# Splitting the Wq/Wk load, transpose and per-head product prologue into two head groups, with matching reordering on all engines

A Trainium2 kernel in raw Bass, reviewed for correctness before it was run.

## The reference

~~~python
import numpy as np
import jax
import jax.numpy as jnp
def _softmax(x, axis=-1):
    return jax.nn.softmax(x, axis=axis)
def _gelu(x):
    return jax.nn.gelu(x, approximate=True)
def _silu(x):
    return jax.nn.silu(x)
def _sigmoid(x):
    return jax.nn.sigmoid(x)
def _layernorm(x, axis=-1, eps=1e-05):
    m = jnp.mean(x, axis=axis, keepdims=True)
    v = jnp.var(x, axis=axis, keepdims=True)
    return (x - m) / jnp.sqrt(v + eps)
def _scatter_add(tgt, idx, src, axis=0):
    return tgt.at[idx].add(src)
def _segment_sum(src, seg, n):
    return jax.ops.segment_sum(src, seg, n)
kernel_name = 'mk_sandwich_d1_jaxref_r8_7156fe'
def setup_inputs(seed: int=0):
    np.random.seed(seed)
    _w = jnp.asarray
    def _L0_attn_setup():
        import jax, jax.numpy as jnp
        import numpy as np
        N_EMBD = 128
        N_HEAD = 16
        HEAD_SIZE = 64
        LN_EPS = 0.001
        key = jax.random.key(seed)
        ks = jax.random.split(key, 7)
        B, S, D, H, E = (4, 256, N_EMBD, N_HEAD, HEAD_SIZE)
        x = jax.random.normal(ks[0], (B, S, D), dtype=jnp.float32)
        scale = 1.0 / np.sqrt(D)
        Wq = jax.random.normal(ks[1], (H, D, E), dtype=jnp.float32) * scale
        Wk = jax.random.normal(ks[2], (H, D, E), dtype=jnp.float32) * scale
        Wv = jax.random.normal(ks[3], (H, D, E), dtype=jnp.float32) * scale
        Wo = jax.random.normal(ks[4], (H * E, D), dtype=jnp.float32) * scale
        gamma = jnp.ones((D,), dtype=jnp.float32)
        beta = jnp.zeros((D,), dtype=jnp.float32)
        return {'x': x, 'Wq': Wq, 'Wk': Wk, 'Wv': Wv, 'Wo': Wo, 'gamma': gamma, 'beta': beta}
    _L0_attn_in = _L0_attn_setup()
    def _L0_ffn_setup():
        import jax, jax.numpy as jnp
        import numpy as np
        S, B, H, F, E, K = (256, 4, 128, 512, 8, 2)
        key = jax.random.key(seed)
        k1, k2, k3, k4 = jax.random.split(key, 4)
        scale_h = 1.0 / np.sqrt(H)
        scale_f = 1.0 / np.sqrt(F)
        return {'x': jax.random.normal(k1, (S, B, H), dtype=jnp.float32), 'router_w': jax.random.normal(k2, (H, E), dtype=jnp.float32) * scale_h, 'w1': jax.random.normal(k3, (E, H, F), dtype=jnp.float32) * scale_h, 'w2': jax.random.normal(k4, (E, F, H), dtype=jnp.float32) * scale_f}
    _L0_ffn_in = _L0_ffn_setup()
    _d = {'L0_attn_x': _L0_attn_in['x'], 'L0_attn_Wq': _L0_attn_in['Wq'], 'L0_attn_Wk': _L0_attn_in['Wk'], 'L0_attn_Wv': _L0_attn_in['Wv'], 'L0_attn_Wo': _L0_attn_in['Wo'], 'L0_attn_gamma': _L0_attn_in['gamma'], 'L0_attn_beta': _L0_attn_in['beta'], 'L0_ffn_router_w': _L0_ffn_in['router_w'], 'L0_ffn_w1': _L0_ffn_in['w1'], 'L0_ffn_w2': _L0_ffn_in['w2']}
    _x0 = _d['L0_attn_x']
    _d['L0_attn_x'] = jax.random.normal(jax.random.fold_in(jax.random.key(seed), 1), (16, 256, 128), dtype=_x0.dtype)
    del _x0
    return _d
def reference(L0_attn_x, L0_attn_Wq, L0_attn_Wk, L0_attn_Wv, L0_attn_Wo, L0_attn_gamma, L0_attn_beta, L0_ffn_router_w, L0_ffn_w1, L0_ffn_w2):
    def _L0_attn_ref(x, Wq, Wk, Wv, Wo, gamma, beta):
        import jax, jax.numpy as jnp
        import numpy as np
        N_EMBD = 128
        N_HEAD = 16
        HEAD_SIZE = 64
        LN_EPS = 0.001
        B, S, D = x.shape
        H, _, E = Wq.shape
        q = jnp.einsum('bsd,hde->bhse', x, Wq)
        k = jnp.einsum('bsd,hde->bhse', x, Wk)
        v = jnp.einsum('bsd,hde->bhse', x, Wv)
        scores = jnp.einsum('bhse,bhte->bhst', q, k)
        causal = jnp.tril(jnp.ones((S, S), dtype=bool))
        scores = jnp.where(causal, scores / jnp.sqrt(jnp.float32(E)), jnp.float32(-jnp.inf))
        attn = jax.nn.softmax(scores, axis=-1)
        out = jnp.einsum('bhst,bhte->bhse', attn, v)
        heads = out.transpose(0, 2, 1, 3).reshape(B, S, H * E)
        y = x + heads @ Wo
        mu = jnp.mean(y, axis=-1, keepdims=True)
        var = jnp.mean(jnp.square(y - mu), axis=-1, keepdims=True)
        y = (y - mu) * jax.lax.rsqrt(var + LN_EPS) * gamma + beta
        return y
    def _L0_ffn_ref(x, router_w, w1, w2):
        import jax, jax.numpy as jnp
        import numpy as np
        S, B, H, F, E, K = (256, 4, 128, 512, 8, 2)
        s, b, h = x.shape
        xt = x.reshape(-1, h)
        logits = xt @ router_w
        probs = jax.nn.softmax(logits, axis=-1)
        top_p, top_i = jax.lax.top_k(probs, K)
        out = jnp.zeros_like(xt)
        for e in range(E):
            gate_e = jnp.sum(jnp.where(top_i == e, top_p, 0.0), axis=-1)
            hidden = jax.nn.gelu(xt @ w1[e], approximate=True)
            out = out + gate_e[:, None] * (hidden @ w2[e])
        return out.reshape(s, b, h)
    x = L0_attn_x
    x = x + _layernorm(_L0_attn_ref(_layernorm(x, axis=-1), L0_attn_Wq, L0_attn_Wk, L0_attn_Wv, L0_attn_Wo, L0_attn_gamma, L0_attn_beta), axis=-1)
    x = x + _layernorm(_L0_ffn_ref(_layernorm(x, axis=-1), L0_ffn_router_w, L0_ffn_w1, L0_ffn_w2), axis=-1)
    return x
_drawn_inputs = setup_inputs
def setup_inputs(seed=0):
    import zlib
    import numpy as np
    out = dict(_drawn_inputs(seed))
    spreads = {'L0_attn_gamma': (1.0, 0.2), 'L0_attn_beta': (0.0, 0.1)}
    factors = {}
    for name, (base, spread) in spreads.items():
        noise = np.random.default_rng([zlib.crc32(name.encode()), seed]).standard_normal(out[name].shape)
        drawn = base * np.exp(spread * noise) if base else spread * noise
        out[name] = jnp.asarray(drawn.astype(out[name].dtype))
    for name, factor in factors.items():
        out[name] = (out[name] * factor).astype(out[name].dtype)
    return out
~~~

## The kernel before

This version passed the check below.

Parts that the change does not touch are left out, as marked.

~~~python
from contextlib import ExitStack
import concourse.bass as bass
from concourse import mybir
ALU = mybir.AluOpType
ACT = mybir.ActivationFunctionType
F32 = mybir.dt.float32
F32R = mybir.dt.float32r
BF16 = mybir.dt.bfloat16
U32 = mybir.dt.uint32
I32 = mybir.dt.int32
AX_X = mybir.AxisListType.X
P = 128
LN_EPS = 1e-5
ATT_EPS = 1e-3
MASKED = -3.0e38
def sandwich_kernel(nc, x, wq, wk, wv, wo, gamma, beta, router_w, w1, w2, out):
    B, S, D = x.shape
    H, _, E = wq.shape
    NE, _, F = w1.shape
    T = S // P
    NP = H // 2
    NF = F // P
    NT = B * T
    GT = 4
    NG = NT // GT
    N = NT * P
    K = 2
    CAP = N + P
    TILES = K * NT + NE
    RING = 8
    EARLY = 3 * RING
    LATE = TILES - EARLY
    assert EARLY <= K * T * (B - 3) - NE
    REC = D + 4
    C_ID, C_GATE = D, D + 1
    SPARE = NE + TILES - K * NT
    assert (D, E, T, NP, F) == (P, P // 2, 2, 8, 512) and NT % GT == 0 and TILES % RING == 0
    x_tiles = x.rearrange("b (t p) d -> b p t d", p=P)
    sent = nc.dram_tensor("sent_rows", ((NE + 1) * CAP, REC), F32, kind="Internal").ap()
    back = nc.dram_tensor("expert_rows", (K * N + SPARE * P, D), F32, kind="Internal").ap()
    back_groups = back[0:K * N, :].rearrange("(r g k p) d -> r g p k d", r=K, k=GT, p=P)
    out_groups = out.rearrange("b (t p) d -> p (b t) d", p=P).rearrange("p (g k) d -> g p k d", k=GT)
    with ExitStack() as ctx:
        def sb(name, shape, dt=F32):
            return ctx.enter_context(nc.sbuf_tensor(name, shape, dt))
        def bank(name):
            return ctx.enter_context(nc.psum_tensor(name, [P, 512], F32))
        sems = {}
        def sem(name):
            if name not in sems:
                sems[name] = ctx.enter_context(nc.semaphore(name))
# ... lines 52 to 159 left out
        y_out = sb("y_out", [P, 2, GT, D])
        S1 = [bank("S1a"), bank("S1b")]
        S0, PT0, PT1, O, M, A = (bank(n) for n in ("S0", "PT0", "PT1", "O", "M", "A"))
        y_mm, y_sb = sem("y_mm"), sem("y_sb")
        s1_mm, s0_mm = sem("s1_mm"), sem("s0_mm")
        mx1, mx0, ex1, ex0 = sem("mx1"), sem("mx0"), sem("ex1"), sem("ex0")
        rc, nrm = sem("rc"), sem("nrm")
        t0_mm, t1_mm = sem("t0_mm"), sem("t1_mm")
        pt0_sb, pt1_sb = sem("pt0_sb"), sem("pt1_sb")
        pv_mm, o_sb = sem("pv_mm"), sem("o_sb")
        got_ld = [sem(f"got_ld{k}") for k in range(RING)]
        back_st = [sem(f"back_st{k}") for k in range(RING)]
        zz_ld = [sem(f"zz_ld{k}") for k in range(4)]
        out_st = [sem(f"out_st{k}") for k in range(2)]
        v_mm, v_done = sem("v_mm"), sem("v_done")
        y_h, y_lo = sem("y_h"), sem("y_lo")
        block = ctx.enter_context(nc.Block())
        up_bank, out_bank, rows_bank = (S1[0], S1[1]), (O, A), S0
        sum_bank = (S1[0], S1[1], S0, PT0)
        m_banks = ((PT1, O), (A, PT0))
        def m_part(m, g, i):
            return m[:, 8 * g + i:8 * g + 8:2, :]
        LAG = 2
        def over_batches(body):
            def run(eng):
                for b in range(LAG + 1):
                    body(b)
                with eng.Fori(LAG + 1, B - 1) as b:
                    body(b)
                for b in range(B - 1, B + LAG):
                    body(b)
            return run
        def there(b, back=0):
            return not isinstance(b, int) or 0 <= b - back < B
        def is_last(b):
            return isinstance(b, int) and b == B - 1
        def at(b, n, size):
            return slice(b * n, b * n + size) if isinstance(b, int) else bass.ds(b * n, size)
        @block.sync
        def _(sp):
            sp.dma_start(x_in[:], x_tiles[0]).then_inc(sem("x_in_ld"), 16)
            sp.dma_start(wq_in, wq.rearrange("h d e -> d h e")).then_inc(sem("wq_ld"), 16)
            sp.dma_start(wk_in, wk.rearrange("h d e -> d h e")).then_inc(sem("wk_ld"), 16)
            sp.dma_start(wv_in[:].rearrange("p (h e) -> p h e", h=H),
                         wv.rearrange("h d e -> d h e")).then_inc(sem("wv_ld"), 16)
            sp.dma_start(wo_sb[:], wo.rearrange("(c p) d -> p c d", p=P)).then_inc(sem("wo_ld"), 16)
            for t in range(T):
                sp.dma_start(gamma_t[:, t, :], gamma.rearrange("(a d) -> a d", a=1).broadcast_to([P, D]))\
                    .then_inc(sem("gb_ld"), 16)
                sp.dma_start(beta_t[:, t, :], beta.rearrange("(a d) -> a d", a=1).broadcast_to([P, D]))\
                    .then_inc(sem("gb_ld"), 16)
            sp.dma_start(rw_sb[:], router_w).then_inc(sem("ffn_ld"), 16)
            sp.dma_start(w1_in[:], w1.rearrange("e d f -> d e f")).then_inc(sem("w1_ld"), 16)
            for e in range(NE):
                sp.dma_start(w2_sb[:, e], w2[e].rearrange("(c p) d -> p c d", p=P)).then_inc(sem("ffn_ld"), 16)
# ... lines 215 to 229 left out
            def load_tiles(it, first):
                rows = table_values(row_of[0:1, at(it, RING, RING)], NE * CAP + (SPARE - NE) * P,
                                    "a tile's rows are in its expert's region or the spare tiles after the last")
                for k in range(RING):
                    if not first:
                        sp.wait_ge(back_st[k], 16 * it)
                    sp.dma_start(got[:, k, :], sent[bass.ds(rows[k], P), :]).then_inc(got_ld[k], 16)
            def batch_and_early(b):
                if isinstance(b, int) and b == B:
                    sp.wait_ge(sem("early_ok"), 1)
                    sp.wait_ge(sem("sent_st"), 16 * K * T * (B - 3))
                    load_tiles(0, True)
                batch(b)
            over_batches(batch_and_early)(sp)
# ... lines 244 to 267 left out
                    sp.wait_ge(sem("y_out_done"), g - 1)
                    sp.dma_start(out_groups[g - 2], y_out[:, g % 2]).then_inc(out_st[g % 2], 16)
            for k in range(2):
                sp.wait_ge(out_st[k], 16 * (NG // 2))
        @block.tensor
        def _(pe):
            mm = nc.tensor.matmul
            def x_transpose(b):
                pe.wait_ge(sem("xn_done"), b + 1)
                for t in range(T):
                    last = nc.tensor.transpose(M[:, t * P:(t + 1) * P], xn[:, t, :], ident[:])
                last.then_inc(sem("xt_mm"), 1)
            pe.wait_ge(sem("ident_ok"), 1)
            x_transpose(0)
            for src, loaded, banks in ((wq_in, "wq_ld", (S1[0], S1[1])), (wk_in, "wk_ld", (S0, PT0))):
                pe.wait_ge(sem(loaded), 16)
                for c in range(NP):
                    last = nc.tensor.transpose(banks[c // 4][:, (c % 4) * P:(c % 4 + 1) * P],
                                               src[:, 2 * c:2 * c + 2, :].rearrange("p h e -> p (h e)"), ident[:])
                last.then_inc(sem("wT_mm"), 1)
            pe.wait_ge(sem("wT_sb"), 2)
            for h in range(H):
                r = E * (h % 2)
                last = mm(m_banks[h // 8][h % 2][:, (h % 8 // 2) * P:(h % 8 // 2 + 1) * P],
                          wqT[r:r + E, h // 2, :], wkT[r:r + E, h // 2, :], start=True, stop=True)
                if h % 8 == 7:
                    last.then_inc(sem("m_mm"), 1)
            def product3(dst, a_hi, a_lo, b_hi, b_lo, start=True):
                mm(dst, a_hi, b_hi, start=start, stop=False, skip_group_check=True)
                mm(dst, a_hi, b_lo, start=False, stop=False, skip_group_check=True)
                return mm(dst, a_lo, b_hi, start=False, stop=True, skip_group_check=True)
            def y_proj(c):
                for k in range(2):
                    h = 2 * c + k
                    last = product3(M[:, k * S:(k + 1) * S], m_hi[:, h, :], m_lo[:, h, :],
                                    xt_hi[:], xt_lo[:], start=(k == 0))
                last.then_inc(y_mm, 1)
            def v_proj(t, half_of_heads):
                cols = slice(half_of_heads * 512, half_of_heads * 512 + 512)
                ts = slice(t * P, (t + 1) * P)
                product3(M[:, :], xt_hi[:, ts], xt_lo[:, ts], wv_hi[:, cols], wv_lo[:, cols]).then_inc(v_mm, 1)
            def scores(c):
                bk = S1[c % 2]
                for k in range(2):
                    product3(bk[:, k * S:(k + 1) * S], yq_hi[:, k, :], yq_lo[:, k, :], xs_hi[:], xs_lo[:],
                             start=(k == 0))
                for k in range(2):
                    last = mm(bk[:, k * S + P:(k + 1) * S], ident_bf[:], mask[:], start=False, stop=True,
                              skip_group_check=True)
                last.then_inc(s1_mm, 1)
            def scores0():
                for k in range(2):
                    mm(S0[:, k * P:(k + 1) * P], yq[:, k, 0:P], xt[:], start=(k == 0), stop=False,
                       skip_group_check=True)
                for k in range(2):
                    last = mm(S0[:, k * P:(k + 1) * P], ident_bf[:], mask[:], start=False, stop=True,
                              skip_group_check=True)
                last.then_inc(s0_mm, 1)
            def pv(c):
                for t, src, cols in ((0, pT0, slice(0, S)), (1, pT1, slice(P, S))):
                    for k in range(2):
                        h = 2 * c + k
                        last = mm(O[k * E:(k + 1) * E, cols], v_sb[:, t, h * E:(h + 1) * E], src[:, k, :],
                                  start=(t == 0), stop=(t == 1), skip_group_check=True)
                last.then_inc(pv_mm, 1)
            def w_o(c):
                for t in range(T):
                    last = mm(A[:, t * D:(t + 1) * D], hT[:, t * P:(t + 1) * P], wo_sb[:, c, :],
                              start=(c == 0 and t == 0), stop=(c == NP - 1), skip_group_check=True)
                if c == NP - 1:
                    last.then_inc(sem("wo_mm"), 1)
            def p_transpose(par):
                for k in range(2):
                    nc.tensor.transpose(PT0[:, k * S:k * S + P], prob[:, par, k, 0:P], ident[:])
                    last = nc.tensor.transpose(PT0[:, k * S + P:(k + 1) * S], prob[:, par, k, P:2 * P], ident[:])
                last.then_inc(t0_mm, 1)
                for k in range(2):
                    last = nc.tensor.transpose(PT1[:, k * P:(k + 1) * P], prob[:, par, k, 2 * P:3 * P], ident[:])
                last.then_inc(t1_mm, 1)
            pe.wait_ge(sem("xt_st"), 1)
            pe.wait_ge(sem("xt_split"), 1)
            pe.wait_ge(sem("m_split"), 2)
            y_proj(0)
            pe.wait_ge(sem("wv_ok"), 1)
            pe.wait_ge(y_sb, 1)
            v_proj(0, 0)
            pe.wait_ge(sem("xt_ok"), 1)
            pe.wait_ge(sem("mask_ok"), 1)
            scores0()
            pe.wait_ge(y_lo, 1)
            pe.wait_ge(sem("xs_ok"), 1)
            scores(0)
            pe.wait_ge(v_done, 1)
            v_proj(1, 0)
            pe.wait_ge(sem("m_split"), 4)
            pe.wait_ge(v_done, 2)
            y_proj(1)
            pe.wait_ge(sem("wo_ld"), 16)
            def batch(b):
                for j in range(NP):
                    p = NP * b + j
                    first = isinstance(b, int) and b == 0
                    nxt = there(b) if j < NP - 1 else there(b, -1)
                    nxt2 = there(b) if j < NP - 2 else there(b, -1)
                    last1 = there(b, 1) if j < 1 else there(b)
                    last2 = there(b, 1) if j < 2 else there(b)
                    if nxt and there(b):
                        pe.wait_ge(y_sb, p + 2)
                        if j == NP - 1:
                            pe.wait_ge(sem("xt_ok"), b + 2)
                        pe.wait_ge(ex0, p + 1)
# ... lines 379 to 469 left out
            def rows_T(n, k, it, first):
                pe.wait_ge(got_ld[k], 16 * (it + 1))
                if not first:
                    pe.wait_ge(sem("g_split"), n)
                nc.tensor.transpose(rows_bank[:, 0:P], got[:, k, 0:D], ident[:]).then_inc(sem("gT_mm"), 1)
            def up(n, k, e, first):
                pe.wait_ge(sem("g_split"), n + 1)
# ... lines 477 to 539 left out
            for g in range(NG):
# ... lines 541 to 543 left out
                for r in range(K):
                    last = mm(sum_bank[g % 4][:], ident[:], zz[:, g % 4, r].rearrange("p t d -> p (t d)"),
                              start=(r == 0), stop=(r == K - 1))
                last.then_inc(sem("z_sum"), 1)
        @block.vector
        def _(dve):
            v = nc.vector
            def stats(kind, src, tiles, done):
                for t in range(tiles):
                    last = v.bn_stats(stat[kind][:, t, :], src[:, t, :])
                return last
            def moments(kind, tiles):
                for t in range(tiles):
                    last = v.bn_aggr(mv[kind][:, t, :], stat[kind][:, t, :])
                return last
            def normalise(kind, dst, src, tiles):
                for t in range(tiles):
                    last = v.tensor_scalar(dst[:, t, :], src[:, t, :], mv[kind][:, t, 0:1], rstd[kind][:, t:t + 1],
                                           ALU.subtract, ALU.mult)
                return last
            def layer_stats(kind, src, tiles, n):
                stats(kind, src, tiles, n)
                dve.drain()
                moments(kind, tiles).then_inc(sem(f"mv_{kind}"), 1)
            dve.wait_ge(sem("x_in_ld"), 16)
            layer_stats("x", x_in, T, 1)
# ... lines 570 to 572 left out
            def x_split(b):
                dve.wait_ge(sem("xt_st"), b + 1)
                v.tensor_copy(xt_hi[:], xt_st[:]).then_inc(sem("xt_h"), 1)
                dve.wait_ge(sem("xt_h"), b + 1)
                v.tensor_tensor(xt_lo[:], xt_st[:], xt_hi[:].bitcast(F32), ALU.subtract).then_inc(sem("xt_split"), 1)
            def y_low(p):
                dve.wait_ge(y_h, p + 1)
                v.tensor_tensor(yq_lo[:], yq[:, :, P:S], yq_hi[:].bitcast(F32), ALU.subtract).then_inc(y_lo, 1)
            def maxima0(p, par):
                dve.wait_ge(s0_mm, p + 1)
                v.tensor_reduce(nmax[:, par, 2:4], S0[:, 0:2 * P].rearrange("p (k t) -> p k t", k=2), AX_X, ALU.max,
                                negate=True).then_inc(mx0, 1)
            def maxima1(p, par):
                dve.wait_ge(s1_mm, p + 1)
                v.tensor_reduce(nmax[:, par, 0:2], S1[par][:].rearrange("p (k t) -> p k t", k=2), AX_X, ALU.max,
                                negate=True).then_inc(mx1, 1)
            dve.wait_ge(sem("rstd_x"), 1)
            normalise("x", xn, x_in, T).then_inc(sem("xn_done"), 1)
            x_split(0)
            dve.wait_ge(sem("xt_split"), 1)
            xs_copy()
            dve.wait_ge(sem("wT_mm"), 2)
            v.tensor_copy(wkT[:, 0:4, :], S0[:].rearrange("p (c d) -> p c d", c=4))
            v.tensor_copy(wkT[:, 4:8, :], PT0[:].rearrange("p (c d) -> p c d", c=4)).then_inc(sem("wT_sb"), 1)
            dve.wait_ge(sem("wv_ld"), 16)
            v.tensor_copy(wv_hi[:], wv_in[:]).then_inc(sem("wv_h"), 1)
            dve.wait_ge(sem("wv_h"), 1)
            v.tensor_tensor(wv_lo[:], wv_in[:], wv_hi[:].bitcast(F32), ALU.subtract).then_inc(sem("wv_ok"), 1)
            for n in range(4):
                g, i = n // 2, n % 2
                dve.wait_ge(sem("m_h"), n + 1)
                v.scalar_tensor_tensor(m_part(m_lo, g, i), m_banks[g][i][:].rearrange("p (c d) -> p c d", c=4),
                                       float(E) ** -0.5, m_part(m_hi, g, i).bitcast(F32), ALU.mult,
                                       ALU.subtract).then_inc(sem("m_split"), 1)
            y_low(0)
            maxima0(0, 0)
            maxima1(0, 0)
            y_low(1)
            def batch(b):
                for j in range(NP):
                    p = NP * b + j
                    par = j % 2
                    if there(b):
                        dve.wait_ge(ex1, p + 1)
                        v.reciprocal(rden[:, par, :], den[:, par, :]).then_inc(rc, 1)
                        if j < NP - 1 or there(b, -1):
                            maxima0(p + 1, (j + 1) % 2)
                        dve.wait_ge(rc, p + 1)
                        for k in range(2):
                            v.tensor_scalar(prob[:, par, k, P:3 * P], prob[:, par, k, P:3 * P],
                                            rden[:, par, k:k + 1], None, ALU.mult)
                            q = v.tensor_scalar(prob[:, par, k, 0:P], prob[:, par, k, 0:P],
                                                rden[:, par, 2 + k:3 + k], None, ALU.mult)
                        q.then_inc(nrm, 1)
                        if j < NP - 1 or there(b, -1):
# ... lines 628 to 662 left out
            def router(r, j):
# ... lines 664 to 679 left out
                if j == 3:
# ... lines 681 to 683 left out
                    dve.drain()
                    v.tensor_tensor(lg[:], logits, over_e(rmax[:]), ALU.subtract).then_inc(sem("lg_done"), 1)
                if j == 4:
                    dve.wait_ge(sem("rexp"), r + 1)
# ... lines 688 to 698 left out
                if j == 5:
# ... lines 700 to 704 left out
                    dve.drain()
                    v.tensor_tensor(sel_bf[:], sel[0][:], sel[1][:], ALU.add).then_inc(sem("sel_ok"), 1)
                if j == 6:
                    if not (isinstance(r, int) and r == 0):
# ... lines 709 to 738 left out
            def tail(b, j):
# ... lines 740 to 745 left out
                if j == 2:
                    dve.wait_ge(sem("rstd_a"), b + 1)
                    normalise("a", z1, att, T).then_inc(sem("z1_done"), 1)
                    if is_last(b):
                        dve.drain()
                        v.tensor_tensor(z2[:], z1[:], gamma_t[:], ALU.mult)
                        dve.drain()
                        v.tensor_tensor(z2[:], z2[:], beta_t[:], ALU.add).then_inc(sem("z2_done"), 1)
                if j == 3:
                    dve.wait_ge(sem("z2_done"), b + 1)
                    layer_stats("z", z2, T, b + 1)
                if j == 6:
                    dve.wait_ge(sem("rstd_z"), b + 1)
                    normalise("z", z3, z2, T).then_inc(sem("z3_done"), 1)
                    if is_last(b):
                        dve.drain()
                        dve.wait_ge(sem("x_res_ld"), 16 * B)
                        v.tensor_tensor(x1[:, at(b, T, T), :], x_res[:], z3[:], ALU.add).then_inc(sem("x1_done"), 1)
            dve.wait_ge(sem("consts_ok"), 1)
            v.tensor_copy(base[:], base0[:])
# ... lines 766 to 837 left out
            def split_rows(n, k):
# ... lines 839 to 841 left out
                v.tensor_tensor(gT_lo[:, k % 2, :], rows_bank[:, 0:P], gT_hi[:, k % 2, :].bitcast(F32),
                                ALU.subtract).then_inc(sem("g_split"), 1)
            def begin_tiles():
                split_rows(0, 0)
                split_rows(1, 1)
            def tile_step(n, k):
                dve.wait_ge(sem("hidT_mm"), n + 1)
                if not (isinstance(n, int) and n < 2):
                    dve.wait_ge(sem("out_mm"), n - 1)
                v.tensor_copy(hidT[:, k % 2, :], PT0[:]).then_inc(sem("hidT_sb"), 1)
                if not (isinstance(n, int) and n + 2 >= TILES):
                    if isinstance(n, int) and n == 0:
# ... lines 854 to 864 left out
            for g in range(NG + 2):
# ... lines 866 to 876 left out
                if 1 <= g <= NG:
                    h = g - 1
                    o = f"o{h % 2}"
                    dve.wait_ge(sem("rstd_o"), h + 1)
                    v.scalar_tensor_tensor(shift[:, h % 2, :], mv[o][:, :, 0], -1.0, rstd[o][:], ALU.mult, ALU.mult)\
                        .then_inc(sem("shift_ok"), 1)
                if g >= 2:
                    h = g - 2
                    dve.wait_ge(sem("zn_done"), h + 1)
                    if h >= 2:
                        dve.wait_ge(out_st[h % 2], 16 * (h // 2))
                    v.tensor_tensor(y_out[:, h % 2], x1[:, h * GT:(h + 1) * GT, :], zn[:, h % 2], ALU.add)\
                        .then_inc(sem("y_out_done"), 1)
        @block.scalar
        def _(act):
            a = nc.scalar
            def xt_copy(b):
                act.wait_ge(sem("xt_mm"), b + 1)
                a.activation(xt_st[:], M[:, 0:S], ACT.Copy).then_inc(sem("xt_st"), 1)
            def y_copy(p):
                act.wait_ge(y_mm, p + 1)
                a.activation(yq[:], M[:].rearrange("p (k s) -> p k s", k=2), ACT.Copy).then_inc(y_sb, 1)
                act.wait_ge(y_sb, p + 1)
                a.activation(yq_hi[:], yq[:, :, P:S], ACT.Copy).then_inc(y_h, 1)
            def xs_copy(b):
                act.wait_ge(sem("xt_split"), b + 1)
                a.activation(xs_hi[:], xt_hi[:].bitcast(F32), ACT.Copy).then_inc(sem("xs_ok"), 1)
            def exps(p, par):
                act.wait_ge(mx0, p + 1)
                for k in range(2):
                    q = a.activation(prob[:, par, k, 0:P], S0[:, k * P:(k + 1) * P], ACT.Exp,
                                     bias=nmax[:, par, 2 + k:3 + k], accum_out=den[:, par, 2 + k:3 + k])
                q.then_inc(ex0, 1)
                act.wait_ge(mx1, p + 1)
                for k in range(2):
                    q = a.activation(prob[:, par, k, P:3 * P], S1[par][:, k * S:(k + 1) * S], ACT.Exp,
                                     bias=nmax[:, par, k:k + 1], accum_out=den[:, par, k:k + 1])
                q.then_inc(ex1, 1)
            def v_copy(n, t, half_of_heads):
                act.wait_ge(v_mm, n)
                a.activation(v_sb[:, t, half_of_heads * 512:half_of_heads * 512 + 512], M[:], ACT.Copy)\
                    .then_inc(v_done, 1)
            def o_copy(p):
                act.wait_ge(pv_mm, p + 1)
                a.activation(hT[:], O[:, 0:S], ACT.Copy).then_inc(o_sb, 1)
            xt_copy(0)
            xs_copy(0)
            act.wait_ge(sem("wT_mm"), 1)
            a.activation(wqT[:, 0:4, :], S1[0][:].rearrange("p (c d) -> p c d", c=4), ACT.Copy)
            a.activation(wqT[:, 4:8, :], S1[1][:].rearrange("p (c d) -> p c d", c=4), ACT.Copy)\
                .then_inc(sem("wT_sb"), 1)
            for n in range(4):
                g, i = n // 2, n % 2
                act.wait_ge(sem("m_mm"), g + 1)
                a.activation(m_part(m_hi, g, i), m_banks[g][i][:].rearrange("p (c d) -> p c d", c=4), ACT.Copy,
                             scale=float(E) ** -0.5).then_inc(sem("m_h"), 1)
            y_copy(0)
            v_copy(1, 0, 0)
            v_copy(2, 1, 0)
            exps(0, 0)
            y_copy(1)
            def batch(b):
                for j in range(NP):
                    p = NP * b + j
                    first = isinstance(b, int) and b == 0
                    if there(b):
                        if j < NP - 2 or there(b, -1):
                            y_copy(p + 2)
                        if j < NP - 1 or there(b, -1):
                            if not (first and j == 0):
                                act.wait_ge(t1_mm, p)
                            exps(p + 1, (j + 1) % 2)
                        if j == 6 and there(b, -1):
                            xs_copy(b + 1)
                    if (there(b) and not (first and j == 0)) or (j == 0 and there(b, 1)):
                        o_copy(p - 1)
                    if there(b):
                        if there(b, -1) and j == 4:
                            act.wait_ge(sem("xt_ok"), b + 1)
                            xt_copy(b + 1)
                        if j in (0, 1):
# ... lines 958 to 960 left out
                    if there(b, 2):
                        if j == 2:
                            act.wait_ge(sem("xfT_mm"), b - 1)
                            a.activation(xfT[:], M[:, 0:S], ACT.Copy).then_inc(sem("xfT_sb"), 1)
                        if j == 3:
                            act.wait_ge(sem("lg_done"), b - 1)
                            a.activation(ex[:], lg[:], ACT.Exp).then_inc(sem("rexp"), 1)
                        if j == 5:
                            if there(b, 3):
                                act.wait_ge(sem("sent_st"), 16 * K * T * (b - 2))
                            for k in range(K):
                                q = a.activation(rec[k][:, :, 0:D], xf[:], ACT.Copy)
                            q.then_inc(sem("rec_ok"), 1)
                    if there(b):
                        act.wait_ge(t0_mm, p + 1)
                        a.activation(pT0[:], PT0[:].rearrange("p (k s) -> p k s", k=2), ACT.Copy)\
                            .then_inc(pt0_sb, 1)
                    if is_last(b) and j == NP - 1:
                        gelu(0, 0, True)
                    if not there(b):
                        tile_step(b - B, j)
            def gelu(n, k, first):
                act.wait_ge(sem("up_mm"), n + 1)
                if not first:
                    act.wait_ge(sem("hidT_mm"), n - 1)
                a.activation(hid[:, k % 2, :], up_bank[k % 2][:], ACT.Gelu_apprx_tanh).then_inc(sem("gelu"), 1)
            def gated(n, k, it):
                act.wait_ge(sem("out_mm"), n + 1)
                if not (isinstance(it, int) and it == 0):
                    act.wait_ge(back_st[k], 16 * it)
                a.activation(yo[:, k, :], out_bank[k % 2][:, 0:D], ACT.Copy, scale=got[:, k, C_GATE:C_GATE + 1])\
                    .then_inc(sem("yo_done"), 1)
            def tile_step(it, k):
# ... lines 994 to 998 left out
                if isinstance(n, int) and n == TILES - 1:
                    gated(n, k, it)
            over_batches(batch)(act)
            act.wait_ge(sem("pads_known"), 1)
            rows = nc.values_load_multi_w_load_instructions(
                pad_row[0:1, :], engines=[mybir.EngineType.Activation], min_val=0, max_val=NE * CAP - P,
# ... lines 1005 to 1007 left out
            for k in range(RING):
                tile_step(EARLY // RING - 1, k)
            with act.Fori(EARLY // RING, TILES // RING - 1) as it:
                for k in range(RING):
                    tile_step(it, k)
            for k in range(RING):
                tile_step(TILES // RING - 1, k)
            for g in range(NG):
                h = g % 2
                act.wait_ge(sem("shift_ok"), g + 1)
                if g >= 2:
                    act.wait_ge(sem("y_out_done"), g - 1)
                for t in range(GT):
                    last_op = a.activation(zn[:, h, t, :], sum_bank[g % 4][:, t * D:(t + 1) * D], ACT.Identity,
                                           bias=shift[:, h, t:t + 1], scale=rstd[f"o{h}"][:, t:t + 1])
                last_op.then_inc(sem("zn_done"), 1)
        @block.gpsimd
        def _(pool):
            q = nc.gpsimd
            q.memset(ident[:], 0.0)
            q.memset(half[:], -0.5)
            q.memset(ln_eps[:], LN_EPS)
            q.memset(att_eps[:], ATT_EPS)
            q.memset(mask[:], 0.0).then_inc(sem("p_set"), 1)
            pool.wait_ge(sem("p_set"), 1)
            q.affine_select(out=ident[:], in_=ident[:], compare_op=ALU.not_equal, fill=1.0, base=0,
                            pattern=[[-1, P]], channel_multiplier=1).then_inc(sem("ident_ok"), 1)
            pool.wait_ge(sem("ident_ok"), 1)
            q.tensor_copy(ident_bf[:], ident[:])
            q.affine_select(out=mask[:], in_=mask[:], compare_op=ALU.is_ge, fill=MASKED, base=0,
                            pattern=[[-1, P]], channel_multiplier=1).then_inc(sem("mask_ok"), 1)
            q.memset(ones_bf[:], 1.0)
            q.memset(earlier[:], 1.0)
            q.memset(ones_row[:], 1.0)
            q.memset(pad_rec[:], 0.0)
            for r in rec:
                q.memset(r[:], 0.0)
            q.iota(iota_e[:], pattern=[[0, T], [1, NE]], base=0, channel_multiplier=0,
                   allow_small_or_imprecise_dtypes=True)
            q.iota(ids[:], pattern=[[N, K], [P, T]], base=0, channel_multiplier=1,
                   allow_small_or_imprecise_dtypes=True)
            q.iota(base0[:], pattern=[[CAP, NE]], base=0, channel_multiplier=0,
                   allow_small_or_imprecise_dtypes=True)
            q.iota(tile_no[:], pattern=[[1, TILES]], base=0, channel_multiplier=0,
                   allow_small_or_imprecise_dtypes=True).then_inc(sem("iota_ok"), 1)
            pool.wait_ge(sem("iota_ok"), 1)
            q.affine_select(out=earlier[:], in_=earlier[:], compare_op=ALU.is_gt, fill=0.0, base=0,
                            pattern=[[1, P]], channel_multiplier=-1).then_inc(sem("consts_ok"), 1)
            q.iota(pad_rec[:, :, C_ID].bitcast(I32), pattern=[[P, SPARE]], base=K * N, channel_multiplier=1)\
                .then_inc(sem("pad_ok"), 1)
            def inverse_root(kind, tiles, eps, n):
                pool.wait_ge(sem(f"mv_{kind}"), n)
                q.tensor_tensor(ve[kind][:, 0:tiles], mv[kind][:, 0:tiles, 1], eps[:, 0:tiles], ALU.add)\
                    .then_inc(sem(f"ve_{kind}"), 1)
                pool.wait_ge(sem(f"ve_{kind}"), n)
                q.tensor_tensor(rstd[kind][:, 0:tiles], ve[kind][:, 0:tiles], half[:, 0:tiles], ALU.pow)\
                    .then_inc(sem(f"rstd_{kind}"), 1)
            inverse_root("x", T, ln_eps, 1)
            pool.wait_ge(sem("gb_ld"), 16 * 2 * T)
            pool.wait_ge(sem("xn_done"), 1)
            q.tensor_copy(xn_res[:], xn[:]).then_inc(sem("xn_kept"), 1)
            pool.wait_ge(sem("w1_ld"), 16)
            q.tensor_copy(w1_hi[:], w1_in[:]).then_inc(sem("w1_h"), 1)
            pool.wait_ge(sem("w1_h"), 1)
            q.tensor_tensor(w1_lo[:], w1_in[:], w1_hi[:].bitcast(F32), ALU.subtract).then_inc(sem("w1_ok"), 1)
            def tail(b):
                inverse_root("a", T, att_eps, b + 1)
                if not (isinstance(b, int) and b == B - 1):
                    q.tensor_copy(xn_res[:], xn[:]).then_inc(sem("xn_kept"), 1)
                if not is_last(b):
                    pool.wait_ge(sem("z1_done"), b + 1)
                    q.tensor_tensor(z2[:], z1[:], gamma_t[:], ALU.mult).then_inc(sem("z_g"), 1)
                    pool.wait_ge(sem("z_g"), b + 1)
                    q.tensor_tensor(z2[:], z2[:], beta_t[:], ALU.add).then_inc(sem("z2_done"), 1)
            def tail_end(b):
                inverse_root("z", T, ln_eps, b + 1)
                if not is_last(b):
                    pool.wait_ge(sem("z3_done"), b + 1)
                    pool.wait_ge(sem("x_res_ld"), 16 * b + 16)
                    q.tensor_tensor(x1[:, at(b, T, T), :], x_res[:], z3[:], ALU.add).then_inc(sem("x1_done"), 1)
            def send(r, choices=range(K)):
                pool.wait_ge(sem("slot_ok"), r + 1)
                pool.wait_ge(sem("rec_ok"), r + 1)
                q.sem_inc(sem("send_turn"), 1)
                for k in choices:
# ... lines 1093 to 1095 left out
            def store(n, k):
                pool.wait_ge(sem("yo_done"), n + 1)
                q.sem_inc(sem("store_turn"), 1)
                q.indirect_dma_start(back, bass.IndirectOffsetOnAxis(ap=got[:, k, C_ID:C_ID + 1].bitcast(I32), axis=0),
# ... lines 1100 to 1103 left out
            def batch(b):
                if there(b) and there(b, -1):
                    inverse_root("x", T, ln_eps, b + 2)
                if there(b, 2) and there(b, 1):
                    inverse_root("f", T, ln_eps, b - 1)
                if there(b) and there(b, 1):
                    tail(b - 1)
# ... lines 1111 to 1134 left out
            for g in range(NG):
                o = f"o{g % 2}"
                pool.wait_ge(sem("mv_o"), g + 1)
                q.tensor_tensor(ve[o][:], mv[o][:, :, 1], ln_eps[:], ALU.add).then_inc(sem("ve_o"), 1)
                pool.wait_ge(sem("ve_o"), g + 1)
                q.tensor_tensor(rstd[o][:], ve[o][:], half[:], ALU.pow).then_inc(sem("rstd_o"), 1)
_INS = ["L0_attn_x", "L0_attn_Wq", "L0_attn_Wk", "L0_attn_Wv", "L0_attn_Wo", "L0_attn_gamma", "L0_attn_beta",
        "L0_ffn_router_w", "L0_ffn_w1", "L0_ffn_w2"]
def kernel(**inputs):
# ... lines 1144 to 1148 left out
    for name in _INS:
        a = np.ascontiguousarray(inputs[name])
        arrays[name] = a
        args.append(nc.dram_tensor(name, a.shape, mybir.dt.from_np(a.dtype), kind="ExternalInput").ap())
    out = nc.dram_tensor("out", arrays["L0_attn_x"].shape, F32, kind="ExternalOutput").ap()
# ... lines 1154 to 1157 left out
~~~

## The change

The prologue built every per-head product of Wq and Wk before the first projection could start. The change loads and transposes the weights in two groups of eight heads and starts on group 0 while group 1 is still arriving. Group 1's products are placed in PE gaps between the first projections, scores and value products. The first layer norm's inverse root moves ahead of the Pool engine's constant setup, so `xn` is ready sooner.

~~~diff
--- before.py
+++ after.py
@@ -172,8 +172,10 @@
         zz_ld = [sem(f"zz_ld{k}") for k in range(4)]
         out_st = [sem(f"out_st{k}") for k in range(2)]
         v_mm, v_done = sem("v_mm"), sem("v_done")
         y_h, y_lo = sem("y_h"), sem("y_lo")
+        wq_ld = [sem(f"wq_ld{g}") for g in range(2)]
+        wk_ld = [sem(f"wk_ld{g}") for g in range(2)]
         block = ctx.enter_context(nc.Block())
         up_bank, out_bank, rows_bank = (S1[0], S1[1]), (O, A), S0
         sum_bank = (S1[0], S1[1], S0, PT0)
         m_banks = ((PT1, O), (A, PT0))
@@ -197,10 +199,12 @@
             return slice(b * n, b * n + size) if isinstance(b, int) else bass.ds(b * n, size)
         @block.sync
         def _(sp):
             sp.dma_start(x_in[:], x_tiles[0]).then_inc(sem("x_in_ld"), 16)
-            sp.dma_start(wq_in, wq.rearrange("h d e -> d h e")).then_inc(sem("wq_ld"), 16)
-            sp.dma_start(wk_in, wk.rearrange("h d e -> d h e")).then_inc(sem("wk_ld"), 16)
+            for g in range(2):
+                hs = slice(8 * g, 8 * g + 8)
+                sp.dma_start(wq_in[:, hs, :], wq[hs].rearrange("h d e -> d h e")).then_inc(wq_ld[g], 16)
+                sp.dma_start(wk_in[:, hs, :], wk[hs].rearrange("h d e -> d h e")).then_inc(wk_ld[g], 16)
             sp.dma_start(wv_in[:].rearrange("p (h e) -> p h e", h=H),
                          wv.rearrange("h d e -> d h e")).then_inc(sem("wv_ld"), 16)
             sp.dma_start(wo_sb[:], wo.rearrange("(c p) d -> p c d", p=P)).then_inc(sem("wo_ld"), 16)
             for t in range(T):
@@ -276,23 +280,30 @@
                 pe.wait_ge(sem("xn_done"), b + 1)
                 for t in range(T):
                     last = nc.tensor.transpose(M[:, t * P:(t + 1) * P], xn[:, t, :], ident[:])
                 last.then_inc(sem("xt_mm"), 1)
-            pe.wait_ge(sem("ident_ok"), 1)
-            x_transpose(0)
-            for src, loaded, banks in ((wq_in, "wq_ld", (S1[0], S1[1])), (wk_in, "wk_ld", (S0, PT0))):
-                pe.wait_ge(sem(loaded), 16)
-                for c in range(NP):
-                    last = nc.tensor.transpose(banks[c // 4][:, (c % 4) * P:(c % 4 + 1) * P],
-                                               src[:, 2 * c:2 * c + 2, :].rearrange("p h e -> p (h e)"), ident[:])
-                last.then_inc(sem("wT_mm"), 1)
-            pe.wait_ge(sem("wT_sb"), 2)
-            for h in range(H):
-                r = E * (h % 2)
-                last = mm(m_banks[h // 8][h % 2][:, (h % 8 // 2) * P:(h % 8 // 2 + 1) * P],
-                          wqT[r:r + E, h // 2, :], wkT[r:r + E, h // 2, :], start=True, stop=True)
+            def w_transpose(g):
+                for src, loaded, bk in ((wq_in, wq_ld[g], S1[g]), (wk_in, wk_ld[g], (S0, PT0)[g])):
+                    pe.wait_ge(loaded, 16)
+                    for c in range(4):
+                        h = 8 * g + 2 * c
+                        last = nc.tensor.transpose(bk[:, c * P:(c + 1) * P],
+                                                   src[:, h:h + 2, :].rearrange("p h e -> p (h e)"), ident[:])
+                    last.then_inc(sem("wT_mm"), 1)
+            def m_products(g, hs):
+                pe.wait_ge(sem("wqT_sb"), g + 1)
+                pe.wait_ge(sem("wkT_sb"), g + 1)
+                for h in hs:
+                    r = E * (h % 2)
+                    last = mm(m_banks[g][h % 2][:, (h % 8 // 2) * P:(h % 8 // 2 + 1) * P],
+                              wqT[r:r + E, h // 2, :], wkT[r:r + E, h // 2, :], start=True, stop=True)
                 if h % 8 == 7:
                     last.then_inc(sem("m_mm"), 1)
+            pe.wait_ge(sem("ident_ok"), 1)
+            w_transpose(0)
+            x_transpose(0)
+            m_products(0, range(8))
+            w_transpose(1)
             def product3(dst, a_hi, a_lo, b_hi, b_lo, start=True):
                 mm(dst, a_hi, b_hi, start=start, stop=False, skip_group_check=True)
                 mm(dst, a_hi, b_lo, start=False, stop=False, skip_group_check=True)
                 return mm(dst, a_lo, b_hi, start=False, stop=True, skip_group_check=True)
@@ -347,8 +358,9 @@
             pe.wait_ge(sem("xt_st"), 1)
             pe.wait_ge(sem("xt_split"), 1)
             pe.wait_ge(sem("m_split"), 2)
             y_proj(0)
+            m_products(1, range(8, 12))
             pe.wait_ge(sem("wv_ok"), 1)
             pe.wait_ge(y_sb, 1)
             v_proj(0, 0)
             pe.wait_ge(sem("xt_ok"), 1)
@@ -358,12 +370,13 @@
             pe.wait_ge(sem("xs_ok"), 1)
             scores(0)
             pe.wait_ge(v_done, 1)
             v_proj(1, 0)
-            pe.wait_ge(sem("m_split"), 4)
+            m_products(1, range(12, 16))
             pe.wait_ge(v_done, 2)
             y_proj(1)
             pe.wait_ge(sem("wo_ld"), 16)
+            pe.wait_ge(sem("m_split"), 4)
             def batch(b):
                 for j in range(NP):
                     p = NP * b + j
                     first = isinstance(b, int) and b == 0
@@ -585,29 +598,34 @@
             def maxima1(p, par):
                 dve.wait_ge(s1_mm, p + 1)
                 v.tensor_reduce(nmax[:, par, 0:2], S1[par][:].rearrange("p (k t) -> p k t", k=2), AX_X, ALU.max,
                                 negate=True).then_inc(mx1, 1)
+            def wk_copy(g):
+                dve.wait_ge(sem("wT_mm"), 2 * g + 2)
+                v.tensor_copy(wkT[:, 4 * g:4 * g + 4, :], (S0, PT0)[g][:].rearrange("p (c d) -> p c d", c=4))\
+                    .then_inc(sem("wkT_sb"), 1)
+            def m_low(g):
+                for i in range(2):
+                    dve.wait_ge(sem("m_h"), 2 * g + i + 1)
+                    v.scalar_tensor_tensor(m_part(m_lo, g, i), m_banks[g][i][:].rearrange("p (c d) -> p c d", c=4),
+                                           float(E) ** -0.5, m_part(m_hi, g, i).bitcast(F32), ALU.mult,
+                                           ALU.subtract).then_inc(sem("m_split"), 1)
             dve.wait_ge(sem("rstd_x"), 1)
             normalise("x", xn, x_in, T).then_inc(sem("xn_done"), 1)
+            wk_copy(0)
             x_split(0)
             dve.wait_ge(sem("xt_split"), 1)
             xs_copy()
-            dve.wait_ge(sem("wT_mm"), 2)
-            v.tensor_copy(wkT[:, 0:4, :], S0[:].rearrange("p (c d) -> p c d", c=4))
-            v.tensor_copy(wkT[:, 4:8, :], PT0[:].rearrange("p (c d) -> p c d", c=4)).then_inc(sem("wT_sb"), 1)
+            m_low(0)
+            wk_copy(1)
             dve.wait_ge(sem("wv_ld"), 16)
             v.tensor_copy(wv_hi[:], wv_in[:]).then_inc(sem("wv_h"), 1)
             dve.wait_ge(sem("wv_h"), 1)
             v.tensor_tensor(wv_lo[:], wv_in[:], wv_hi[:].bitcast(F32), ALU.subtract).then_inc(sem("wv_ok"), 1)
-            for n in range(4):
-                g, i = n // 2, n % 2
-                dve.wait_ge(sem("m_h"), n + 1)
-                v.scalar_tensor_tensor(m_part(m_lo, g, i), m_banks[g][i][:].rearrange("p (c d) -> p c d", c=4),
-                                       float(E) ** -0.5, m_part(m_hi, g, i).bitcast(F32), ALU.mult,
-                                       ALU.subtract).then_inc(sem("m_split"), 1)
             y_low(0)
             maxima0(0, 0)
             maxima1(0, 0)
+            m_low(1)
             y_low(1)
             def batch(b):
                 for j in range(NP):
                     p = NP * b + j
@@ -918,23 +936,27 @@
                     .then_inc(v_done, 1)
             def o_copy(p):
                 act.wait_ge(pv_mm, p + 1)
                 a.activation(hT[:], O[:, 0:S], ACT.Copy).then_inc(o_sb, 1)
+            def wq_copy(g):
+                act.wait_ge(sem("wT_mm"), 2 * g + 1)
+                a.activation(wqT[:, 4 * g:4 * g + 4, :], S1[g][:].rearrange("p (c d) -> p c d", c=4), ACT.Copy)\
+                    .then_inc(sem("wqT_sb"), 1)
+            def m_high(g):
+                act.wait_ge(sem("m_mm"), g + 1)
+                for i in range(2):
+                    a.activation(m_part(m_hi, g, i), m_banks[g][i][:].rearrange("p (c d) -> p c d", c=4), ACT.Copy,
+                                 scale=float(E) ** -0.5).then_inc(sem("m_h"), 1)
+            wq_copy(0)
             xt_copy(0)
             xs_copy(0)
-            act.wait_ge(sem("wT_mm"), 1)
-            a.activation(wqT[:, 0:4, :], S1[0][:].rearrange("p (c d) -> p c d", c=4), ACT.Copy)
-            a.activation(wqT[:, 4:8, :], S1[1][:].rearrange("p (c d) -> p c d", c=4), ACT.Copy)\
-                .then_inc(sem("wT_sb"), 1)
-            for n in range(4):
-                g, i = n // 2, n % 2
-                act.wait_ge(sem("m_mm"), g + 1)
-                a.activation(m_part(m_hi, g, i), m_banks[g][i][:].rearrange("p (c d) -> p c d", c=4), ACT.Copy,
-                             scale=float(E) ** -0.5).then_inc(sem("m_h"), 1)
+            m_high(0)
+            wq_copy(1)
             y_copy(0)
             v_copy(1, 0, 0)
+            exps(0, 0)
             v_copy(2, 1, 0)
-            exps(0, 0)
+            m_high(1)
             y_copy(1)
             def batch(b):
                 for j in range(NP):
                     p = NP * b + j
@@ -1035,8 +1057,16 @@
             pool.wait_ge(sem("ident_ok"), 1)
             q.tensor_copy(ident_bf[:], ident[:])
             q.affine_select(out=mask[:], in_=mask[:], compare_op=ALU.is_ge, fill=MASKED, base=0,
                             pattern=[[-1, P]], channel_multiplier=1).then_inc(sem("mask_ok"), 1)
+            def inverse_root(kind, tiles, eps, n):
+                pool.wait_ge(sem(f"mv_{kind}"), n)
+                q.tensor_tensor(ve[kind][:, 0:tiles], mv[kind][:, 0:tiles, 1], eps[:, 0:tiles], ALU.add)\
+                    .then_inc(sem(f"ve_{kind}"), 1)
+                pool.wait_ge(sem(f"ve_{kind}"), n)
+                q.tensor_tensor(rstd[kind][:, 0:tiles], ve[kind][:, 0:tiles], half[:, 0:tiles], ALU.pow)\
+                    .then_inc(sem(f"rstd_{kind}"), 1)
+            inverse_root("x", T, ln_eps, 1)
             q.memset(ones_bf[:], 1.0)
             q.memset(earlier[:], 1.0)
             q.memset(ones_row[:], 1.0)
             q.memset(pad_rec[:], 0.0)
@@ -1054,16 +1084,8 @@
             q.affine_select(out=earlier[:], in_=earlier[:], compare_op=ALU.is_gt, fill=0.0, base=0,
                             pattern=[[1, P]], channel_multiplier=-1).then_inc(sem("consts_ok"), 1)
             q.iota(pad_rec[:, :, C_ID].bitcast(I32), pattern=[[P, SPARE]], base=K * N, channel_multiplier=1)\
                 .then_inc(sem("pad_ok"), 1)
-            def inverse_root(kind, tiles, eps, n):
-                pool.wait_ge(sem(f"mv_{kind}"), n)
-                q.tensor_tensor(ve[kind][:, 0:tiles], mv[kind][:, 0:tiles, 1], eps[:, 0:tiles], ALU.add)\
-                    .then_inc(sem(f"ve_{kind}"), 1)
-                pool.wait_ge(sem(f"ve_{kind}"), n)
-                q.tensor_tensor(rstd[kind][:, 0:tiles], ve[kind][:, 0:tiles], half[:, 0:tiles], ALU.pow)\
-                    .then_inc(sem(f"rstd_{kind}"), 1)
-            inverse_root("x", T, ln_eps, 1)
             pool.wait_ge(sem("gb_ld"), 16 * 2 * T)
             pool.wait_ge(sem("xn_done"), 1)
             q.tensor_copy(xn_res[:], xn[:]).then_inc(sem("xn_kept"), 1)
             pool.wait_ge(sem("w1_ld"), 16)
~~~

## The check

The check is the build for the chip, then a run in the instruction-level simulator with its race detector on. The run must end, and the outputs must be finite and agree with the reference within bounds. The ways it can end:

A. it passes
B. a data race: two accesses to the same memory (SBUF, PSUM or DRAM) that nothing orders, a PSUM bank conflict among them
C. a semaphore race: a wait that different increments can meet, or an increment or clear that is not ordered with a wait and can change what the wait sees
D. deadlock or hang: instructions wait on each other for ever, whether the build finds the cycle, the simulator stops, or the run times out
E. NaN or inf turns up in an output or on the way
F. wrong values: finite, but they differ from the reference by more than the check allows
G. a read of memory that was never written or still holds another tile's data, or an access out of bounds
H. the build refuses the kernel: no space, an operand or instruction that the hardware rules do not allow, or a check of the builder such as low-precision accumulation
I. the chip stops the program with an error

## The review, before the run

**Order and deadlock.** PE now runs as follows:
- `w_transpose(0)` (`wT_mm` 1, 2), `x_transpose(0)`, `m_products(0, range(8))` (`m_mm` 1), `w_transpose(1)` (`wT_mm` 3, 4), `y_proj(0)`
- heads 8–11, `v_proj(0, 0)`, `scores0()`, `scores(0)`, `v_proj(1, 0)`
- heads 12–15 (`m_mm` 2), `y_proj(1)`, then `m_split` 4

ACT runs `wq_copy(0)`, `xt_copy`, `xs_copy`, `m_high(0)`, `wq_copy(1)`, `y_copy(0)`, `v_copy(1)`, `exps(0, 0)`, `v_copy(2)`, `m_high(1)`, `y_copy(1)`. DVE runs `wk_copy(0)`, `x_split`, `xs_copy`, `m_low(0)`, `wk_copy(1)`, the wv split, `y_low(0)`, both maxima, `m_low(1)`, `y_low(1)`.

The tight waits all resolve:
- `m_split` 2 before `y_proj(0)` needs only `m_mm` 1.
- `wqT_sb` 2 and `wkT_sb` 2 need `wT_mm` 3 and 4, issued before `y_proj(0)`.
- `exps(0, 0)` before `v_copy(2, 1, 0)` needs `s0_mm` 1 and `s1_mm` 1. Neither depends on `v_done` 2.
- `m_low(1)` before `y_low(1)` matches ACT's `m_high(1)` before `y_copy(1)`.

**Semaphore counts.** `wT_mm` reaches 4, waited on at `2 * g + 1` and `2 * g + 2`. `wqT_sb` is raised only by ACT and `wkT_sb` only by DVE, so neither wait can be met by the wrong increment. `m_h` and `m_split` reach 4. Each of the four load semaphores belongs to one DMA and is waited on at 16. `if h % 8 == 7` sits after the loop: the last `h` is 7, 11 or 15, so `m_mm` rises exactly twice.

**PSUM banks.**
- S1[0] and S0 are read by the group 0 copies. `m_products(0)` waits for both copies before `scores0` and `scores(0)` write those banks.
- PT0 holds group 1's Wk transpose, then heads 9, 11, 13 and 15. `wkT_sb` 2 orders `wk_copy(1)` before the first of them.
- A has no earlier user.
- PT1 and O are read by `m_high(0)` and `m_low(0)`. Batch 0 writes PT0, PT1, O and A only after `m_split` 4.
- S1[1] is released by `wqT_sb` 2.
- M passes through `xt_st`, `y_sb` 1, `v_done` 1 and `v_done` 2, each waited for before the next write.

By the Trainium skill's PSUM page, concurrent access by two engines to one bank and quadrant is an error. ACT and DVE meet here only on different banks: `m_low` takes a bank after its `m_h`, while ACT is on the other. Each product is one `start=True, stop=True` matmul, so splitting a bank's four products into two pairs clears bits but no data.

**SBUF.** `y_proj(1)` reads heads 2 and 3, covered by `m_split` 2. Heads 8–15 are first read in the batches, after `m_split` 4. `yq` and `yq_lo` are rewritten only through `y_mm` 2, after `scores0` and `scores(0)`. The half loads write `wq_in[:, hs, :]`, disjoint from the half PE reads.

**Pool.** The moved `inverse_root("x", ...)` reads `half` and `ln_eps`. Both are set before the memset carrying `p_set`, which Pool has waited on. `mv_x` needs only `x_in_ld`. `ident_ok` and `mask_ok` are already issued, so nothing loops back.

**Shapes and numerics.** `wq[hs]` rearranged is [128, 8, 64], equal to its destination. In `w_transpose`, `h = 8 * g + 2 * c` pairs heads as `wqT[:, 4 * g + c]` expects. Arithmetic is unchanged. About three semaphores are added.

**Least trusted place.** `wq_in` and `wk_in` are used without `[:]`, so they look like views of another buffer whose definition is not shown. Their second halves now stay live until `wT_mm` 4, while `m_hi` and `m_lo` heads 0–7 and `wkT[:, 0:4]` are written earlier. A view over one of those would race. A view over a buffer first written after `v_mm` 1, such as `v_sb` or `x1`, stays safe. An unseen wait on `wT_mm` 2 meaning "all transposed" would also be stale. No shown line points to either.

A 0.86, B 0.07, C 0.01, D 0.02, E 0.005, F 0.015, G 0.01, H 0.01, I 0.00.
Forecast: A.

## The result

The version passed the check.

## Which parts matter

Each of these was run through the same check:

- the change without its part at lines 922 to 1065 (from `xt_copy(0)`) of the kernel before: read memory that it had not written, or went out of bounds ("RuntimeError: Attempt to read data for psum tensor S1b (id: 2) accessed memory that's uninitialized")

## Why

**What the run with a part left out shows.** The part that starts at `xt_copy(0)` covers both the ACT reordering and the Pool move. Without it, ACT keeps the old prologue, which waits for `wT_mm` 1 and then copies S1[0] and S1[1].

On the new PE, `wT_mm` 1 means that `w_transpose(0)` has filled S1[0] alone. S1[1] is first written in `w_transpose(1)`, which stands after `m_products(0, range(8))`. That call waits for `wqT_sb`, and the old ACT code never raises it. So the copy from S1[1] must meet an unwritten bank, and the tool names it: "psum tensor S1b".

The slip is a wait left at its old number after the meaning of that number changed. In the full change, `act.wait_ge(sem("wT_mm"), 2 * g + 1)` pairs each bank with its own count. PE raises `wT_mm` in the order Wq 0, Wk 0, Wq 1, Wk 1, so DVE's `2 * g + 2` fits too. Behind the bad read the mixed version would also hang on `wqT_sb`; that was not reached.

**Group 1's products among other work.**
- PE order is `y_proj(0)`, heads 8–11, `v_proj(0, 0)`, `scores0()`, `scores(0)`, `v_proj(1, 0)`, heads 12–15, and only head 15 raises `m_mm` to 2.
- ACT has `exps(0, 0)` before `m_high(1)`, and DVE has both maxima before `m_low(1)`. The maxima need only scores that PE issues before heads 12–15, so the chain moves forward.
- Suppose `m_low(1)` stood before the maxima, where the old loop had it. DVE would wait there for `m_h` 3. ACT raises `m_h` 3 in `m_high(1)`, behind `exps(0, 0)`, which waits for `mx0`. DVE raises `mx0` in `maxima0(0, 0)`, behind `m_low(1)`. That closes a cycle (not run).
- Suppose `m_high(1)` stood before `y_copy(0)`. ACT would wait for `m_mm` 2. PE raises it after `v_proj(0, 0)`, which waits for `y_sb` 1. ACT raises that in `y_copy(0)`, behind the wait (not run).

**Banks used again.** PT0 holds Wk's second transpose and then the products of heads 9, 11, 13 and 15. `pe.wait_ge(sem("wkT_sb"), g + 1)` with g = 1 holds those products until `wk_copy(1)` has read the bank. S0 and S1[0] are free for scores because `m_products(0, range(8))` has waited for both group 0 copies. A bank's four products arrive in two pairs, each with `start=True, stop=True` on its own columns, so nothing accumulates across the pause.

**The later `m_split` wait.** `y_proj(1)` reads heads 2 and 3, which `m_split` 2 covers. The wait for 4 now stands just before the batches, which first read heads 8–15 and write O, PT1, PT0 and A for other uses. It orders those accesses after `m_low(1)` directly. Whether other waits, such as those behind `nrm`, would order them without it rests partly on lines left out (not run).

**Pool.** The moved `inverse_root("x", T, ln_eps, 1)` reads `half` and `ln_eps`, both written before the memset that raises `p_set`, which Pool has waited for. `mv_x` comes from DVE, which waits only for `x_in_ld` there.

**What stays open.** One run left out ACT and Pool together, so it says nothing about Pool alone. Whether `wq_in` and `wk_in` share memory with another buffer cannot be read from the lines printed; the pass with the race detector on shows only that no conflict was found.

## On a chip

The orders above rest on semaphores and each engine's program order in the code, so they do not depend on simulated timing; the Trainium skill's PSUM page says that two engines meeting in one bank and quadrant raise an error on the chip, which makes those waits matter there too. Whether the prologue gets faster, and how the hi and lo splits round on silicon, rests on nothing shown.

## The review in hindsight

The forecast was right. The deciding step was writing out each engine's new order and matching the waits it lists to the increments that meet them. In particular, "`wT_mm` reaches 4, waited on at `2 * g + 1` and `2 * g + 2`" names the pairing that the left-out run breaks.

The deadlock list has one real gap. It checks that `exps(0, 0)` depends on nothing late, and that "`m_low(1)` before `y_low(1)` matches ACT's `m_high(1)` before `y_copy(1)`". It does not set DVE's maxima, which stand before `m_low(1)`, against ACT's `exps(0, 0)`, which stands before `m_high(1)`. That pair would close a cycle if DVE's order were swapped, and the printed order settles it.

The largest remaining doubt, memory shared by `wq_in` and `wk_in`, was fairly marked as not readable from the shown lines; the pass did not bear it out.

## What to carry to other kernels

When a stage is split into groups, a count of its semaphores can take a new meaning, as `wT_mm` 1 did here while `m_mm` 1 did not, so every consumer on every engine must be re-read for what is actually written at that count. In the run with a part left out, one engine with the old wait read a PSUM bank that the producer had not yet filled. Re-check the unchanged numbers as carefully as the new ones.
